# A change to a kernel

A Trainium2 kernel in raw Bass. Each change is traced through the code before it is run; then its result is given, and at the end why.

## The inputs

From the reference program:

~~~python
kernel_name = 'mk_early_fusion_embed_d1_tok_img512_r4_985651'
~~~

The reference program's inputs, by name, type and shape:

~~~text
x: float32 [4, 512, 64, 2]
x_txt: int32 [4, 77]
mask_BS_f1_0: float32 [4, 77]
L0_tok_w1: float32 [64, 8]
L0_tok_w2: float32 [64, 8]
L0_tok_w3: float32 [64, 64]
L0_tok_w4: float32 [64, 8]
L0_tok_w5: float32 [64, 8]
L0_tok_w6: float32 [64, 64]
L0_tok_w7: float32 [64, 8]
L0_tok_w8: float32 [64, 8]
L0_tok_w9: float32 [64, 64]
L0_tok_w10: float32 [64, 8]
L0_tok_w11: float32 [64, 8]
L0_tok_w12: float32 [64, 64]
L0_tok_alpha: float32 [1]
L0_tok_gamma: float32 [1]
L0_txt_item_emb: float32 [100001, 128]
L0_txt_pos_emb: float32 [200, 128]
L0_txt_Wq: float32 [4, 128, 128]
L0_txt_bq: float32 [4, 128]
L0_txt_Wk: float32 [4, 128, 128]
L0_txt_bk: float32 [4, 128]
L0_txt_Wv: float32 [4, 128, 128]
L0_txt_bv: float32 [4, 128]
L0_txt_Wo: float32 [4, 128, 128]
L0_txt_bo: float32 [4, 128]
L0_txt_ln1_g: float32 [4, 128]
L0_txt_ln1_b: float32 [4, 128]
L0_txt_ln2_g: float32 [4, 128]
L0_txt_ln2_b: float32 [4, 128]
L0_txt_W1: float32 [4, 128, 512]
L0_txt_b1: float32 [4, 512]
L0_txt_W2: float32 [4, 512, 128]
L0_txt_b2: float32 [4, 128]
L0_txt_lnf_g: float32 [128]
L0_txt_lnf_b: float32 [128]
L0_attn_W_q: float32 [128, 128]
L0_attn_W_k: float32 [128, 128]
L0_attn_W_v: float32 [512, 128]
L0_attn_W_out: float32 [128, 512]
L0_ffn_ln_g: float32 [128]
L0_ffn_ln_b: float32 [128]
L0_ffn_Wq: float32 [128, 128]
L0_ffn_Wk: float32 [128, 128]
L0_ffn_Wv: float32 [128, 128]
L0_ffn_Wo: float32 [128, 128]
L0_ffn_qn_g: float32 [64]
L0_ffn_kn_g: float32 [64]
L0_ffn_gate_W: float32 [128, 8]
L0_ffn_gate_b: float32 [8]
L0_ffn_W1: float32 [8, 128, 512]
L0_ffn_b1: float32 [8, 512]
L0_ffn_W2: float32 [8, 512, 128]
L0_ffn_b2: float32 [8, 128]
~~~

## The kernel

This version passes the check below. Parts that the changes do not touch are left out, as marked.

~~~python
from contextlib import ExitStack
import concourse.bass as bass
from concourse import mybir
F32 = mybir.dt.float32
F32R = mybir.dt.float32r
BF16 = mybir.dt.bfloat16
I32 = mybir.dt.int32
U32 = mybir.dt.uint32
ALU = mybir.AluOpType
ACT = mybir.ActivationFunctionType
AX = mybir.AxisListType
P = 128
BATCH, TOK, CH = 4, 512, 64
TXT = 77
D = 2 * CH
TT = TOK // P
TILES = TT + 1
T = TOK + TXT
ROWS = [P] * TT + [TXT]
NEG = -1.0e30
DQ = CH // 8
UNITS = 4 * TT
LAYERS, HEADS, HD, FF = 4, 8, 16, 512
# ... lines 24 to 43 left out
def fusion_kernel(nc, A, out):
    ctx = ExitStack()
    with ctx:
# ... lines 47 to 51 left out
        vec_txt = [("bq", LAYERS), ("bk", LAYERS), ("g1", LAYERS), ("c1", LAYERS), ("g2", LAYERS),
                   ("c2", LAYERS), ("b1", LAYERS * KT)]
# ... lines 54 to 73 left out
        bq4 = sb("bq4", [P, LAYERS])
        qkg = sb("qkg", [P, 1])
        mv_l = sb("mv_l", [P, TILES_ALL, 2])
        va_l = sb("va_l", [P, TILES_ALL])
        rs_l = sb("rs_l", [P, TILES_ALL])
        nb_l = sb("nb_l", [P, TILES_ALL])
        mv_f = sb("mv_f", [P, TILES_ALL, 2])
        va_f = sb("va_f", [P, TILES_ALL])
        vb_f = sb("vb_f", [P, TILES_ALL])
        rs_f = sb("rs_f", [P, TILES_ALL])
        nb_f = sb("nb_f", [P, TILES_ALL])
        minus = sb("minus", [P, 2 * TILES])
        st5 = sb("st5", [P, 2, TILES, 6])
        mv5 = sb("mv5", [P, 2 * TILES, 2])
        xn = sb("xn", [P, 2, TILES, D])
        sT = sb("sT", [P, 2, TP])
        w_lraw = sb("w_lraw", [P, 6, D])
        w_loraw = sb("w_loraw", [P, LH * LV])
        w_lT = sb("w_lT", [P, 6 * P])
        w_loT = sb("w_loT", [P, 4, D])
        ones = sb("ones", [P, T])
        causal01 = sb("causal01", [P, P])
        w_fqkv = sb("w_fqkv", [P, 3 * D])
        w_fo = sb("w_fo", [P, D])
        w_gate = sb("w_gate", [P, E])
        gb_r = sb("gb_r", [P, E])
        b2_e = sb("b2_e", [2 * E, D])
        identb = sb("identb", [P, P], BF16)
        causalb = sb("causalb", [P, P], BF16)
        w1_h = sb("w1_h", [P, E, EF], F32R)
        w1_l = sb("w1_l", [P, E, EF], F32R)
        w2_e = sb("w2_e", [P, E * EK, D])
        lg = sb("lg", [P, GT, E])
        lgm = sb("lgm", [P, GT])
        gate = sb("gate", [P, GT, E])
        txt_acc = sb("txt_acc", [P, len(TXT_ROWS), D])
        first_half = ExitStack()
        def sb1(name, shape, dt=F32):
            return first_half.enter_context(nc.sbuf_tensor(name, shape, dt))
        x_in = sb1("x_in", [P, TT, D])
        w_qk_in = sb1("w_qk_in", [P, 2, 4, DQ])
        w_qk = sb1("w_qk", [P, 2, 4, 32])
        low_sel = sb1("low_sel", [P, 2, 4])
        low_rows = sb1("low_rows", [P, 2])
        q_high = sb1("q_high", [P, TOK], F32R)
        k_high = sb1("k_high", [P, TOK], F32R)
        w_tv = sb1("w_tv", [P, 4 * CH])
# ... lines 121 to 126 stand in the diff
        nmax = sb1("nmax", [P, UNITS])
        psum_e = sb1("psum_e", [P, UNITS])
        rsum = sb1("rsum", [P, UNITS])
        intra = sb1("intra", [P, 2, CH])
        tx = sb1("tx", [TXT, BATCH, D])
        tx_res = sb1("tx_res", [TXT, BATCH, D])
        tx_n = sb1("tx_n", [TXT, BATCH, D])
        tx_st = sb1("tx_st", [TXT, BATCH, 6])
        tx_mv = sb1("tx_mv", [TXT, BATCH, 2])
        tx_ve = sb1("tx_ve", [TXT, BATCH])
        tx_rs = sb1("tx_rs", [TXT, BATCH])
        tok_idx = sb1("tok_idx", [TXT, BATCH], I32)
        pos = sb1("pos", [TXT, D])
        padrow = sb1("padrow", [TXT, BATCH, TXT])
        causal_t = sb1("causal_t", [TXT, TXT])
        tmask = sb1("tmask", [TXT, BATCH, TXT], BF16)
        w_q = sb1("w_q", [D, D])
        w_k = sb1("w_k", [D, D])
        w_v = sb1("w_v", [D, D])
        w_o = sb1("w_o", [D, D])
        w_1 = sb1("w_1", [D, FF])
        w_2 = sb1("w_2", [P, KT, D])
        bv_r = sb1("bv_r", [TXT, LAYERS, D])
        bo_r = sb1("bo_r", [TXT, LAYERS, D])
        b2_r = sb1("b2_r", [TXT, LAYERS, D])
        lnf_g = sb1("lnf_g", [TXT, D])
        lnf_b = sb1("lnf_b", [TXT, D])
        hT = sb1("hT", [P, SEQ4])
        tqT = sb1("tqT", [P, SEQ4])
        kbd = sb1("kbd", [P, BATCH, HEADS * TXT])
        tv = sb1("tv", [TXT, BATCH, HEADS, HD + 1])
        ts = sb1("ts", [TXT, BATCH, HEADS * TXT])
        tpT = sb1("tpT", [TXT, BATCH, HEADS * TXT])
        tnm = sb1("tnm", [TXT, BATCH, HEADS])
        trs = sb1("trs", [TXT, BATCH, HEADS])
        tctx = sb1("tctx", [TXT, BATCH, D])
        cT = sb1("cT", [P, SEQ4])
        gact = sb1("gact", [P, KT, SEQ4])
        w1_raw = sb1("w1_raw", [P, 2, EF])
        first_half.close()
        y_all = sb("y_all", [P, POS])
        y_h = sb("y_h", [P, POS], F32R)
        y_l = sb("y_l", [P, POS], F32R)
        linear_part = ExitStack()
        def sb2(name, shape, dt=F32):
            return linear_part.enter_context(nc.sbuf_tensor(name, shape, dt))
        lt1 = sb2("lt1", [P, 2, T])
        lt2 = sb2("lt2", [P, 2, T])
        lz = sb2("lz", [P, 2, TP])
        lq = sb2("lq", [P, 2, T])
        lk = sb2("lk", [P, 2, T])
        lv = sb2("lv", [P, 2, TILES, LH * LV])
        lktok = sb2("lktok", [P, 2, TT, P])
        lden = sb2("lden", [P, 2, TILES, LH])
        lrexp = sb2("lrexp", [P, 2, TILES, LH, LD])
        lqbd = sb2("lqbd", [P, 2, 2, P])
        la = sb2("la", [P, 2, LH, P])
        lo = sb2("lo", [P, 2, 4, P])
        lsbd = sb2("lsbd", [P, 2, LH * LV])
        linear_part.close()
        gate_parts = sb("gate_parts", [P, GT, 2, E], F32R)
        w2_h = sb("w2_h", [P, E * EK, D], F32R)
        w2_l = sb("w2_l", [P, E * EK, D], F32R)
        gate_sel = sb("gate_sel", [2 * E, E, P], F32R)
        attention_part = ExitStack()
        def sb3(name, shape, dt=F32):
            return attention_part.enter_context(nc.sbuf_tensor(name, shape, dt))
        CHUNKS = [(0, 3), (3, TILES)]
        BANK_LQ, BANK_LTXT, BANK_LK, BANK_LV = 0, 1, 2, 3
        COL_LK, COL_LQ = P, 2 * P
        TILE_ORDER = [3, 4, 2, 1, 0]
        FU = 2 * FH * TILES
        qkv = sb3("qkv", [P, 2, TILES, 3 * D])
        sq = sb3("sq", [P, 2, TILES, 2 * D])
        ss = sb3("ss", [P, 2, TILES, 2 * FH])
        ssr = sb3("ssr", [P, 2, TILES, 2 * FH])
        fq = sb3("fq", [P, 2, T])
        fk = sb3("fk", [P, 2, T])
        fp = sb3("fp", [P, 2, T])
        fpn = sb3("fpn", [P, 2, T])
        fpT = sb3("fpT", [P, 2, 512])
        fnm = sb3("fnm", [P, FU])
        fsum = sb3("fsum", [P, FU])
        frs = sb3("frs", [P, FU])
        foT = sb3("foT", [P, 2, T])
        attention_part.close()
        hid = sb("hid", [P, 4, TOK])
        hid_h = sb("hid_h", [P, 2, EK, TOK], F32R)
        hid_l = sb("hid_l", [P, 2, EK, TOK], F32R)
        gated = sb("gated", [P, 2, TOK])
        acc = sb("acc", [P, TOK])
        gateT = sb("gateT", [2 * E, TOK], F32R)
        gate_c = sb("gate_c", [P, 4, 2 * E])
        ps = ctx.enter_context(nc.psum_tensor("ps", [P, 8, 512], F32))
        psf = ps[:, :, :].rearrange("p b n -> p (b n)")
        def banks(first, width, rows_=P):
# ... lines 223 to 229 stand in the diff
                  tx_score tx_shift tx_exp tx_pt tx_pT tx_pv tx_ctx tx_ct tx_cT tx_o
                  tx_f1 tx_g tx_f2 seq_tok
                  block_params l_weights e_loaded e_high e_split l_wT l_wT_done
                  stat_tok rstd_lin stat_h rstd_h
                  la_norm la_normT la_hT la_qk la_min la_exp la_feat la_vfull la_vdone la_qz la_den la_rden la_rT la_q
                  la_ktps la_ktok la_qbd la_at la_masked la_ot la_lo la_state la_sbd la_y seq_tile lin_free
                  fa_xn fa_xT fa_hT fa_qkv fa_qkv_sb fa_ss fa_rs fa_norm fa_T fa_qT fa_kT fa_s fa_max fa_exp fa_pn
                  fa_pt fa_pT_act fa_pT_dve fa_o fa_oT y_ps y_done y_high y_split
                  g_ps g_shift g_exp g_chunk g_tps g_T b2_ps acc_init txt_moved w2_split
                  up up_done hid_split gate_ps down acc_used acc_done y_turned chunk_done stored""").split():
            S[n] = sem(n)
        AT_NORM1, AT_TURN1, AT_PROJECT = 1, 2, 3
        AT_SCORES = [4, 5, 6, 7]
        AT_TURN = [5, 6, 7, 8]
        AT_VALUES = [6, 7, 8, 9]
        AT_CTX_TURN, AT_OUT, AT_NORM2, AT_TURN2, AT_UP, AT_DOWN = 10, 11, 12, 15, 16, 17
        AT_SPLIT = 13
        HALF = HEADS * TXT // 2
        BANK_XT, BANK_Q, BANK_K, BANK_V = 0, 1, 0, 2
        BANK_S, BANK_T, BANK_O = 0, 2, 3
        BANK_TX = 4
        BANK_TV, BANK_TQ, BANK_TK = 5, 6, 7
        BANK_TY, BANK_TPT, BANK_TC = 5, 6, 7
        BANKS_UP = [5, 6, 7, 4]
        block = ctx.enter_context(nc.Block())
        def nth(turn, per_turn, k):
            return turn * per_turn + k
        def add_bias(pool, rows_, l):
            pool.tensor_tensor(tx_res[:, :, :], tx[:, :, :],
                               rows_[:, bass.ds(l, 1), :].broadcast_to([TXT, BATCH, D]), ALU.add).then_inc(S["tx_resid"], 1)
        @block.sync
        def _(sp):
            tokw = [("w1", 0, 0), ("w4", 0, 1), ("w7", 1, 2), ("w10", 1, 3)]
            tokk = [("w2", 0, 0), ("w5", 1, 1), ("w8", 1, 2), ("w11", 0, 3)]
            tokv = [("w3", 0, 0), ("w6", 1, 1), ("w9", 1, 2), ("w12", 0, 3)]
            sp.dma_start(x_in[:, :, :], A["x"][0].rearrange("(t p) c s -> p t (c s)", p=P)).then_inc(S["x_loaded"], 16)
            sp.dma_start(tok_idx[:, :], A["x_txt"].rearrange("b s -> s b"), allow_slow_non_contiguous=True).then_inc(S["txt_ids"], 16)
            sp.wait_ge(S["const_pool"], 1)
            for name, chan, a in tokw:
                sp.dma_start(w_qk_in[chan:D:2, 0, a, :], A[f"L0_tok_{name}"]).then_inc(S["qk_weights"], 16)
            for name, chan, a in tokk:
                sp.dma_start(w_qk_in[chan:D:2, 1, a, :], A[f"L0_tok_{name}"]).then_inc(S["qk_weights"], 16)
            for name, chan, a in tokv:
                sp.dma_start(w_tv[chan:D:2, CH * a:CH * (a + 1)], A[f"L0_tok_{name}"]).then_inc(S["qk_weights"], 16)
            def param(dst, src):
                sp.dma_start(dst, src).then_inc(S["params"], 16)
            param(mix[:, 0:1], A["L0_tok_alpha"].partition_broadcast(P))
            param(mix[:, 1:2], A["L0_tok_gamma"].partition_broadcast(P))
            for n, src in (("bq", "txt_bq"), ("bk", "txt_bk"), ("g1", "txt_ln1_g"), ("c1", "txt_ln1_b"),
                           ("g2", "txt_ln2_g"), ("c2", "txt_ln2_b")):
                param(vrow[VEC[n]:VEC[n] + LAYERS, :], A[f"L0_{src}"])
            param(vrow[VEC["b1"]:VEC["b1"] + LAYERS * KT, :], A["L0_txt_b1"].rearrange("l (j p) -> (l j) p", p=P))
# ... lines 282 to 310 left out
            with sp.Fori(1, BATCH) as b:
                sp.wait_ge(S["proj_full"], nth(b, 5, -4))
# ... lines 313 to 340 left out
            for b in range(BATCH):
                sp.wait_ge(S["chunk_done"], b + 1)
                sp.dma_start(out[b, 0:TOK, :].rearrange("(t p) c -> p t c", p=P), seq[:, TILES * b:TILES * b + TT, :]).then_inc(S["stored"], 16)
            sp.wait_ge(S["chunk_done"], BATCH + 1)
            for b, r0, tile_, p0, n in TXT_PIECES:
                sp.dma_start(out[b, TOK + r0:TOK + r0 + n, :], txt_acc[p0:p0 + n, tile_, :]).then_inc(S["stored"], 16)
            sp.wait_ge(S["stored"], 16 * (BATCH + len(TXT_PIECES)))
        @block.gpsimd
        def _(pool):
            pool.memset(w_qk_in[:, :, :, :], 0.0)
            pool.memset(w_tv[:, :], 0.0)
            pool.memset(ident[:, :], 0.0)
            pool.drain().then_inc(S["const_pool"], 1)
            pool.affine_select(out=ident[:, :], in_=ident[:, :], compare_op=ALU.not_equal, fill=1.0,
                               base=0, pattern=[[-1, P]], channel_multiplier=1)
            pool.memset(w_qk[:, :, :, :], 0.0)
            pool.memset(low_sel[:, :, :], -1.0)
            pool.drain()
            for k, low in enumerate((2 * DQ, DQ)):
                pool.affine_select(out=low_sel[:, k, :], in_=low_sel[:, k, :], compare_op=ALU.is_ge, fill=0.0,
                                   base=-low, pattern=[[-32, 4]], channel_multiplier=1)
            pool.drain()
            for k, low in enumerate((2 * DQ, DQ)):
                pool.affine_select(out=low_sel[:, k, :], in_=low_sel[:, k, :], compare_op=ALU.is_gt, fill=0.0,
                                   base=low + DQ, pattern=[[32, 4]], channel_multiplier=-1)
            pool.drain().then_inc(S["const_pool"], 1)
            pool.memset(neghalf[:, :], -0.5)
            pool.memset(eps[:, :], 1e-5)
            pool.memset(tiny[:, :], 1e-12)
            pool.memset(minus[:, :], -1.0)
            pool.memset(hmask[:, :], 1.0)
            pool.memset(causal_t[:, :], 0.0)
            pool.memset(identb[:, :], 0.0)
            pool.memset(causalb[:, :], 0.0)
            pool.wait_ge(S["txt_ids"], 16)
            for b in range(BATCH):
                pool.indirect_dma_start(
                    out=tx[:, b, :], out_offset=None, in_=A["L0_txt_item_emb"],
                    in_offset=bass.IndirectOffsetOnAxis(ap=tok_idx[:, b:b + 1].bitcast(U32), axis=0),
                ).then_inc(S["txt_embed"], 16)
            pool.memset(ones[:, :], 1.0)
            pool.memset(causal01[:, :], 1.0)
            pool.memset(sT[:, :, :], 0.0)
            pool.drain()
            pool.affine_select(out=causal_t[:, :], in_=causal_t[:, :], compare_op=ALU.is_ge, fill=NEG,
                               base=0, pattern=[[-1, TXT]], channel_multiplier=1)
            pool.affine_select(out=identb[:, :], in_=identb[:, :], compare_op=ALU.not_equal, fill=1.0,
                               base=0, pattern=[[-1, P]], channel_multiplier=1)
            pool.affine_select(out=causalb[:, :], in_=causalb[:, :], compare_op=ALU.is_ge, fill=NEG,
                               base=0, pattern=[[-1, P]], channel_multiplier=1)
            pool.affine_select(out=causal01[:, :], in_=causal01[:, :], compare_op=ALU.is_ge, fill=0.0,
                               base=0, pattern=[[1, P]], channel_multiplier=-1)
            pool.affine_select(out=hmask[:, :], in_=hmask[:, :], compare_op=ALU.is_ge, fill=0.0,
                               base=0, pattern=[[-HD, HEADS]], channel_multiplier=1)
            pool.drain()
# ... lines 396 to 401 stand in the diff
                pool.drain()
                pool.tensor_tensor(tx_rs[:, :], tx_ve[:, :], neghalf[0:TXT, 0:BATCH], ALU.pow).then_inc(S["tx_rstd"], 1)
            def deviations(tiles, n):
                pool.tensor_tensor(va_l[:, tiles], mv_l[:, tiles, 1], eps[:, 0:n], ALU.add)
                pool.tensor_tensor(nb_l[:, tiles], mv_l[:, tiles, 0], minus[:, 0:n], ALU.mult)
                pool.drain()
                pool.tensor_tensor(rs_l[:, tiles], va_l[:, tiles], neghalf[:, 0:n], ALU.pow)
                pool.drain()
                pool.tensor_tensor(nb_l[:, tiles], nb_l[:, tiles], rs_l[:, tiles], ALU.mult).then_inc(S["rstd_lin"], 1)
# ... lines 411 to 427 stand in the diff
                for i in range(TILES):
                    for s in range(2):
                        if i == 0:
                            pool.wait_ge(S["la_q"], nth(p, 2, s + 1))
                        else:
                            pool.wait_ge(S["la_at"], nth(p, 2 * TILES, 2 * i + s - 1))
                        r = ROWS[i]
                        pool.tensor_tensor(lqbd[:, s, :, 0:r], lq[:, s, i * P:i * P + r].unsqueeze(1).broadcast_to([P, 2, r]),
                                           hpair[:, :].unsqueeze(2).broadcast_to([P, 2, r]), ALU.mult).then_inc(S["la_qbd"], 1)
                pool.wait_ge(S["stat_h"], nth(p, 1, 1))
                tiles = bass.ds(p * 2 * TILES, 2 * TILES)
                pool.tensor_tensor(va_f[:, tiles], mv_f[:, tiles, 1], eps[:, 0:2 * TILES], ALU.add)
                pool.drain()
                pool.tensor_tensor(rs_f[:, tiles], va_f[:, tiles], neghalf[:, 0:2 * TILES], ALU.pow)
                pool.drain()
                pool.tensor_tensor(vb_f[:, tiles], rs_f[:, tiles], rs_f[:, tiles], ALU.mult)
                pool.drain()
                pool.tensor_tensor(vb_f[:, tiles], vb_f[:, tiles], mv_f[:, tiles, 1], ALU.mult)
                pool.drain()
                pool.tensor_tensor(vb_f[:, tiles], vb_f[:, tiles], eps[:, 0:2 * TILES], ALU.add)
                pool.drain()
                pool.tensor_tensor(va_f[:, tiles], vb_f[:, tiles], neghalf[:, 0:2 * TILES], ALU.pow)
                pool.drain()
                pool.tensor_tensor(rs_f[:, tiles], rs_f[:, tiles], va_f[:, tiles], ALU.mult)
                pool.tensor_tensor(nb_f[:, tiles], mv_f[:, tiles, 0], minus[:, 0:2 * TILES], ALU.mult)
                pool.drain()
                pool.tensor_tensor(nb_f[:, tiles], nb_f[:, tiles], rs_f[:, tiles], ALU.mult).then_inc(S["rstd_h"], 1)
            pool.wait_ge(S["block_params"], 16 * (8 + E))
            with pool.Fori(0, PAIRS) as p:
                for g, (t0, t1) in enumerate(CHUNKS):
                    for s in range(2):
                        pool.wait_ge(S["fa_ss"], nth(p, 2 * TILES, 2 * (t1 - 1) + s + 1))
                        pool.tensor_tensor(ss[:, s, t0:t1, :], ss[:, s, t0:t1, :], tiny[:, 0:4 * (t1 - t0)].rearrange("p (t h) -> p t h", h=4), ALU.add)
                        pool.drain()
                        pool.tensor_tensor(ssr[:, s, t0:t1, :], ss[:, s, t0:t1, :], neghalf[:, 0:4 * (t1 - t0)].rearrange("p (t h) -> p t h", h=4), ALU.pow).then_inc(S["fa_rs"], 1)
                half = bass.ds(p * (E * EK // 2), E * EK // 2)
                pool.tensor_copy(w2_h[:, half, :], w2_e[:, half, :])
                pool.drain()
                pool.tensor_tensor(w2_l[:, half, :], w2_e[:, half, :], w2_h[:, half, :].bitcast(F32), ALU.subtract).then_inc(S["w2_split"], 1)
                for s in range(2):
                    pool.wait_ge(S["y_high"], nth(p, 2, s + 1))
                    for cols in (bass.ds((2 * p + s) * TOK, TOK), bass.ds(BATCH * TOK + (2 * p + s) * TXT, TXT)):
                        op = pool.tensor_tensor(y_l[:, cols], y_all[:, cols], y_h[:, cols].bitcast(F32), ALU.subtract)
                    op.then_inc(S["y_split"], 1)
        @block.tensor
        def _(pe):
            def transpose(dst, src, rows_in):
                return pe.transpose(dst, src, ident[0:rows_in, 0:rows_in])
            def tok_turn_x(b):
                pe.wait_ge(S["x_loaded"], nth(b, 16, 16))
                for t in range(TT):
                    mm = transpose(ps[:, BANK_XT, t * P:(t + 1) * P], x_in[:, t, :], P)
                mm.then_inc(S["proj_full"], 1)
            def tok_project_qk(b):
                pe.wait_ge(S["xT_ready"], nth(b, 1, 1))
                for k, bank in enumerate((BANK_Q, BANK_K)):
                    pe.matmul(ps[:, bank, :], w_qk[:, k, :, :].rearrange("p a r -> p (a r)"), xT[:, :], start=True, stop=True).then_inc(S["proj_full"], 1)
            def tok_project_v(b):
                pe.wait_ge(S["out_done"], nth(b, UNITS, 1))
                for half in range(2):
                    for t in range(2):
                        tile_ = 2 * half + t
                        mm = pe.matmul(ps[:, BANK_V + half, t * 256:(t + 1) * 256], xT[:, tile_ * P:(tile_ + 1) * P],
                                       w_tv[:, :], start=True, stop=True)
                    mm.then_inc(S["proj_full"], 1)
            def tok_scores(b, n):
# ... lines 494 to 504 stand in the diff
                    pe.wait_ge(S["va_ready"], nth(b, 1, 1))
                    pe.wait_ge(S["vb_ready"], nth(b, 1, 1))
                else:
                    pe.wait_ge(S["probT_ready"], nth(b, UNITS, n))
                for j in range(TT):
                    mm = transpose(ps[:, BANK_T, j * P:(j + 1) * P], prob[:, n % 2, j * P:(j + 1) * P], P)
                mm.then_inc(S["probT_full"], 1)
            def tok_values(b, n):
                a = n % 4
# ... lines 514 to 521 stand in the diff
                for b in range(BATCH):
                    mm = transpose(ps[:, BANK_TX, b * TXT:(b + 1) * TXT], tx_n[:, b, :], TXT)
                mm.then_inc(S["tx_normT"], 1)
            def txt_project(l):
                pe.wait_ge(S["tx_hT"], nth(l, 2, 1))
                pe.wait_ge(S["wk_loaded"], nth(l, 16, 16))
                pe.matmul(ps[:, BANK_TK, 0:SEQ4], w_k[:, :], hT[:, :], start=True, stop=True).then_inc(S["tx_k"], 1)
                pe.wait_ge(S["wq_loaded"], nth(l, 16, 16))
                pe.matmul(ps[:, BANK_TQ, 0:SEQ4], w_q[:, :], hT[:, :], start=True, stop=True).then_inc(S["tx_q"], 1)
                pe.wait_ge(S["wv_loaded"], nth(l, 16, 16))
                for b in range(BATCH):
                    mm = pe.matmul(ps[0:TXT, BANK_TV, b * D:(b + 1) * D], hT[:, b * TXT:(b + 1) * TXT], w_v[:, :], start=True, stop=True)
                mm.then_inc(S["tx_v"], 1)
            def txt_scores(l, b):
                if b == 0:
                    pe.wait_ge(S["tx_qs"], nth(l, 1, 1))
                    pe.wait_ge(S["tx_vs"], nth(l, 1, 1))
                else:
                    pe.wait_ge(S["tx_shift"], nth(l, BATCH, b))
                pe.wait_ge(S["tx_kbd"], nth(l, BATCH, b + 1))
                for g in range(2):
                    pe.matmul(ps[0:TXT, BANK_TX + g, 0:HALF], tqT[:, b * TXT:(b + 1) * TXT],
                              kbd[:, b, g * HALF:(g + 1) * HALF], start=True, stop=False)
                    mm = pe.matmul(ps[0:TXT, BANK_TX + g, 0:HALF], identb[0:TXT, 0:TXT],
                                   tmask[:, b, :].unsqueeze(1).broadcast_to([TXT, HEADS // 2, TXT]), start=False, stop=True)
                mm.then_inc(S["tx_score"], 1)
            def txt_turn_probs(l, b, g):
                pe.wait_ge(S["tx_exp"], nth(l, BATCH, b + 1))
                if 2 * b + g >= 1:
                    pe.wait_ge(S["tx_pT"], nth(l, 2 * BATCH, 2 * b + g))
                for k in range(HEADS // 2):
                    h = g * HEADS // 2 + k
                    mm = transpose(ps[0:TXT, BANK_TPT, k * TXT:(k + 1) * TXT], ts[:, b, h * TXT:(h + 1) * TXT], TXT)
                mm.then_inc(S["tx_pt"], 1)
            def txt_values(l, b):
                pe.wait_ge(S["tx_pT"], nth(l, 2 * BATCH, 2 * b + 2))
                if b == 0:
                    pe.wait_ge(S["tx_kbd"], nth(l, BATCH, BATCH))
                else:
                    pe.wait_ge(S["tx_ctx"], nth(l, BATCH, b))
                for h in range(HEADS):
                    mm = pe.matmul(ps[0:TXT, BANK_TC, h * (HD + 1):(h + 1) * (HD + 1)],
                                   tpT[:, b, h * TXT:(h + 1) * TXT], tv[:, b, h, :], start=True, stop=True)
                mm.then_inc(S["tx_pv"], 1)
            def txt_turn_ctx(l):
                pe.wait_ge(S["tx_ctx"], nth(l, BATCH, BATCH))
                pe.wait_ge(S["tx_shift"], nth(l, BATCH, BATCH))
# ... lines 569 to 590 left out
            def first_loop_turn(t, last=False):
                tok_project_v(t)
                for n in range(UNITS + 2):
# ... lines 594 to 609 left out
                    if n == UNITS and not last:
# ... lines 611 to 615 left out
                    if n == UNITS + 1 and not last:
# ... lines 617 to 633 left out
            with pe.Fori(0, BATCH - 1) as t:
                first_loop_turn(t)
            first_loop_turn(BATCH - 1, last=True)
# ... lines 637 to 644 left out
            pe.wait_ge(S["tx_norm"], 2 * LAYERS + 1)
# ... lines 646 to 655 left out
            PAIR_ROWS = P // 4
            def la_scores(p, s, i):
# ... lines 658 to 661 left out
                for g in range(4):
                    rows_ = slice(g * PAIR_ROWS, (g + 1) * PAIR_ROWS)
                    mm = pe.matmul(ps[0:r, BA + g, 0:2 * r], lk[rows_, s, i * P:i * P + r],
                                   lqbd[rows_, s, :, 0:r], start=True, stop=True)
# ... lines 666 to 681 left out
            def la_state(p, s, i):
                if i >= 1:
                    pe.wait_ge(S["la_sbd"], nth(p, 2 * TT, 2 * (i - 1) + s + 1))
                for g in range(4):
                    rows_ = slice(g * PAIR_ROWS, (g + 1) * PAIR_ROWS)
                    mm = pe.matmul(ps[rows_, BS + s, 0:2 * LV], lktok[:, s, i, rows_], lv[:, s, i, 2 * g * LV:2 * (g + 1) * LV],
# ... lines 688 to 696 left out
            with pe.Fori(0, PAIRS) as p:
# ... lines 698 to 702 left out
                for s in range(2):
                    pe.wait_ge(S["la_hT"], nth(p, 4, s + 1))
                    for w, bank in ((w_key, BANK_LK), (w_query, BANK_LQ)):
                        pe.matmul(ps[:, 4 * s + bank, :], w, sT[:, s, 0:TOK], start=True, stop=True).then_inc(S["la_qk"], 1)
                for i in range(TILES):
# ... lines 708 to 715 left out
                    if i == 3:
                        for s in range(2):
                            pe.wait_ge(S["la_hT"], nth(p, 4, s + 3))
                            for w, col in ((w_key, COL_LK), (w_query, COL_LQ)):
                                pe.matmul(ps[:, 4 * s + BANK_LTXT, col:col + TXT], w, sT[:, s, TOK:T], start=True, stop=True).then_inc(S["la_qk"], 1)
# ... lines 721 to 793 left out
            with pe.Fori(0, PAIRS) as p:
# ... lines 795 to 866 left out
                    turn_back(c - 1, [P] * TT)
                up(1)
                pe.wait_ge(S["g_T"], nth(c, 1, 1))
                pe.matmul(ps[:, 4, 0:width], b2_e[:, :], gateT[:, 0:width].bitcast(F32), start=True, stop=True).then_inc(S["b2_ps"], 1)
                if not first:
                    pe.wait_ge(S["chunk_done"], c)
                gates(0)
                down(0)
                for e in range(1, E):
                    if e < E - 1:
                        up(e + 1)
                    if e == 1:
                        pe.wait_ge(S["acc_init"], nth(c, 1, 1))
                    gates(e)
                    down(e)
            def turn_back(c, rows):
                pe.wait_ge(S["acc_done"], nth(c, 1, 1))
                for i, r in enumerate(rows):
                    mm = transpose(ps[0:r, 5, i * P:(i + 1) * P], acc[:, i * P:i * P + r], P)
                mm.then_inc(S["y_turned"], 1)
            experts(0, [P] * TT, slice(0, TOK), first=True)
            with pe.Fori(1, BATCH) as c:
                experts(c, [P] * TT, bass.ds(c * TOK, TOK))
            experts(BATCH, TXT_ROWS, slice(BATCH * TOK, POS))
            turn_back(BATCH, TXT_ROWS)
        @block.vector
        def _(dve):
            def one(buffer, k):
                return buffer[:, bass.ds(k, 1), :].rearrange("p a d -> p (a d)")
            def seq_at(k):
                return one(seq, k)
            dve.sem_inc(S["out_done"], 1)
            dve.sem_inc(S["lin_free"], 2)
            dve.memset(tv[:, :, :, HD:HD + 1], 1.0)
            dve.memset(seq[:, :, :], 0.0)
            def tok_queries_keys(b):
                for k, (dst, high, bank, ready) in enumerate(((qT, q_high, BANK_Q, "q_ready"), (kT, k_high, BANK_K, "k_ready"))):
                    dve.wait_ge(S["qk_high"], nth(b, 2, k + 1))
                    dve.scalar_tensor_tensor(dst[:, :], high[:, :].bitcast(F32), low_rows[:, k:k + 1], ps[:, bank, :],
                                             ALU.mult, ALU.add).then_inc(S[ready], 1)
            def tok_max(b, n):
                dve.wait_ge(S["score_full"], nth(b, UNITS, n + 1))
                dve.tensor_reduce(nmax[:, n:n + 1], ps[:, n % 2, :], AX.X, ALU.max, negate=True).then_inc(S["max_ready"], 1)
            def tok_rsum(b, n):
                dve.wait_ge(S["prob_ready"], nth(b, UNITS, n + 1))
                dve.reciprocal(rsum[:, n:n + 1], psum_e[:, n:n + 1])
            def tok_out(b, n):
# ... lines 914 to 920 stand in the diff
                    dst = seq[:, bass.ds(b * TILES + i, 1), s * CH:(s + 1) * CH]
                    dve.scalar_tensor_tensor(dst, o.unsqueeze(1), rsum[:, n:n + 1], intra[:, s, :].unsqueeze(1), ALU.mult, ALU.add).then_inc(S["out_done"], 1)
            def norm_stats(l, k):
                for b in range(BATCH):
                    dve.bn_stats(tx_st[:, b, :], tx[:, b, :])
                dve.drain()
                for b in range(BATCH):
                    mm = dve.bn_aggr(tx_mv[:, b, :], tx_st[:, b, :])
                mm.then_inc(S["tx_stat"], 1)
            def normalise(l, k):
                dve.wait_ge(S["tx_rstd"], nth(l, 2, k))
                for b in range(BATCH):
                    mm = dve.tensor_scalar(tx_n[:, b, :], tx[:, b, :], tx_mv[:, b, 0:1], tx_rs[:, b:b + 1], ALU.subtract, ALU.mult)
                mm.then_inc(S["tx_norm"], 1)
            def scale_turned(l, k, g, c):
                dve.wait_ge(S["tx_normT"], nth(l, 2, k))
                dve.tensor_scalar(hT[:, :], ps[:, BANK_TX, 0:SEQ4], vcol[:, bass.ds(VEC[g] + l, 1)], vcol[:, bass.ds(VEC[c] + l, 1)],
                                  ALU.mult, ALU.add).then_inc(S["tx_hT"], 1)
            def txt_kbd(l, b):
                dve.scalar_tensor_tensor(
                    kbd[:, b, :].rearrange("p (h t) -> p h t", h=HEADS),
                    ps[:, BANK_TK, b * TXT:(b + 1) * TXT].unsqueeze(1).broadcast_to([P, HEADS, TXT]),
                    vcol[:, bass.ds(VEC["bk"] + l, 1)],
                    hmask[:, :].unsqueeze(2).broadcast_to([P, HEADS, TXT]), ALU.add, ALU.mult).then_inc(S["tx_kbd"], 1)
            def txt_vs(l):
                dve.wait_ge(S["tx_v"], nth(l, 1, 1))
                dve.wait_ge(S["params_later"], 16 * 5)
                for b in range(BATCH):
                    mm = dve.tensor_tensor(tv[:, b, :, 0:HD], ps[0:TXT, BANK_TV, b * D:(b + 1) * D].rearrange("p (h d) -> p h d", h=HEADS),
                                           bv_r[:, bass.ds(l, 1), :].rearrange("p a (h d) -> p (a h) d", h=HEADS), ALU.add)
                mm.then_inc(S["tx_vs"], 1)
            def txt_shift(l, b):
                dve.wait_ge(S["tx_score"], nth(l, BATCH, b + 1))
                scores = ps[0:TXT, BANK_TX:BANK_TX + 2, 0:HALF].rearrange("p g (h t) -> p g h t", t=TXT)
                dve.tensor_reduce(tnm[:, b, :].rearrange("p (g h) -> p g h", g=2), scores, AX.X, ALU.max, negate=True)
                dve.drain()
                dve.tensor_tensor(ts[:, b, :].rearrange("p (g h t) -> p g h t", g=2, h=HEADS // 2), scores,
                                  tnm[:, b, :].rearrange("p (g h) -> p g h", g=2).unsqueeze(3).broadcast_to([TXT, 2, HEADS // 2, TXT]),
                                  ALU.add).then_inc(S["tx_shift"], 1)
            def txt_context(l, b):
                dve.wait_ge(S["tx_pv"], nth(l, BATCH, b + 1))
                o = ps[0:TXT, BANK_TC, 0:HEADS * (HD + 1)].rearrange("p (h d) -> p h d", h=HEADS)
                dve.reciprocal(trs[:, b, :], o[:, :, HD])
                dve.drain()
                dve.tensor_tensor(tctx[:, b, :].rearrange("p (h d) -> p h d", h=HEADS), o[:, :, 0:HD],
                                  trs[:, b, :].unsqueeze(2).broadcast_to([TXT, HEADS, HD]), ALU.mult).then_inc(S["tx_ctx"], 1)
            def txt_residual(l, product, k):
# ... lines 968 to 973 left out
            def first_loop_turn(t, last=False):
                for n in range(UNITS + 2):
# ... lines 976 to 1005 left out
                    if n == UNITS + 1 and not last:
# ... lines 1007 to 1023 left out
            for part in range(3):
                cols = slice(part * DQ, (part + 1) * DQ)
                dve.tensor_scalar(w_qk[:, 0, :, cols], w_qk_in[:, 0, :, :], DQ ** -0.5, None, ALU.mult)
# ... lines 1027 to 1034 left out
            dve.tensor_scalar(padrow[:, :, :], padrow[:, :, :], 0.0, NEG, ALU.is_equal, ALU.mult)
            dve.drain()
            dve.tensor_tensor(tmask[:, :, :], padrow[:, :, :], causal_t[:, :].unsqueeze(1).broadcast_to([TXT, BATCH, TXT]), ALU.add)
            dve.tensor_scalar(bq4[:, :], vcol[:, VEC["bq"]:VEC["bq"] + LAYERS], HD ** -0.5, None, ALU.mult)
# ... lines 1039 to 1042 left out
            with dve.Fori(0, BATCH - 1) as t:
                first_loop_turn(t)
            first_loop_turn(BATCH - 1, last=True)
            normalise(LAYERS, 1)
            dve.drain()
            dve.tensor_tensor(tx_n[:, :, :], tx_n[:, :, :], lnf_g[:, :].unsqueeze(1).broadcast_to([TXT, BATCH, D]), ALU.mult)
# ... lines 1049 to 1058 left out
            def la_features(p, s, text):
                k0 = 4 * text + 2 * s
                cols = slice(TOK, T) if text else slice(0, TOK)
# ... lines 1062 to 1071 left out
            def la_running(p):
                dve.drain()
                for s in range(2):
                    dve.tensor_tensor_scan(lz[:, s, 0:T], ones[:, :], lk[:, s, :], 0.0, ALU.mult, ALU.add)
                dve.drain()
                for s in range(2):
                    dve.tensor_tensor(lz[:, s, 0:T], lz[:, s, 0:T], lq[:, s, :], ALU.mult).then_inc(S["la_qz"], 1)
# ... lines 1079 to 1086 left out
            def la_mask(p, s, i):
                r = ROWS[i]
                dve.wait_ge(S["la_at"], nth(p, 2 * TILES, 2 * i + s + 1))
                dve.tensor_tensor(la[0:r, s, :, 0:r].rearrange("p (g h) t -> p g h t", g=4),
                                  ps[0:r, 4:8, 0:2 * r].rearrange("p g (h t) -> p g h t", h=2),
                                  causal01[0:r, 0:r].unsqueeze(1).unsqueeze(1).broadcast_to([r, 4, 2, r]),
                                  ALU.mult).then_inc(S["la_masked"], 1)
            def la_keep_state(p, s, i):
                dve.wait_ge(S["la_state"], nth(p, 2 * TT, 2 * i + s + 1))
                dve.tensor_tensor(lsbd[:, s, :].rearrange("p (g h v) -> p g h v", g=4, h=2),
                                  ps[:, 2 + s, 0:2 * LV].rearrange("p (h v) -> p h v", h=2).unsqueeze(1).broadcast_to([P, 4, 2, LV]),
                                  hmask[:, :].rearrange("p (g h) -> p g h", g=4).unsqueeze(3).broadcast_to([P, 4, 2, LV]), ALU.mult).then_inc(S["la_sbd"], 1)
# ... lines 1099 to 1103 left out
            with dve.Fori(0, PAIRS) as p:
# ... lines 1105 to 1110 left out
                for s in range(2):
                    dve.wait_ge(S["la_rT"], nth(p, 2, s + 1))
                    dve.tensor_tensor(lq[:, s, :], banks(4 * s + 2, T), lq[:, s, :], ALU.mult).then_inc(S["la_q"], 1)
# ... lines 1114 to 1139 left out
            dve.scalar_tensor_tensor(qkg[:, :], vcol_f[:, VEC["qn"]:VEC["qn"] + 1], FD ** 0.5,
                                     vcol_f[:, VEC["kn"]:VEC["kn"] + 1], ALU.mult, ALU.mult)
# ... lines 1142 to 1148 left out
            def scale(p, n):
# ... lines 1150 to 1156 left out
                dve.tensor_scalar(fpn[0:r, s, 0:width], fp[0:r, s, 0:width], frs[0:r, n:n + 1], None, ALU.mult).then_inc(S["fa_pn"], 1)
# ... lines 1158 to 1168 left out
            with dve.Fori(0, PAIRS) as p:
                for s in range(2):
                    dve.wait_ge(S["fa_xT"], nth(p, 2, s + 1))
                    dve.tensor_scalar(sT[:, s, 0:T], banks(4 * s, T), vcol_f[:, VEC["fg"]:VEC["fg"] + 1],
                                      vcol_f[:, VEC["fc"]:VEC["fc"] + 1], ALU.mult, ALU.add).then_inc(S["fa_hT"], 1)
                def lengths(i):
                    for s in range(2):
                        dve.wait_ge(S["fa_qkv_sb"], nth(p, 2 * TILES, 2 * i + s + 1))
                        dve.tensor_tensor(sq[:, s, i, :], qkv[:, s, i, 0:2 * D], qkv[:, s, i, 0:2 * D], ALU.mult)
# ... lines 1178 to 1182 left out
                for g, (t0, t1) in enumerate(CHUNKS):
                    for s in range(2):
                        dve.wait_ge(S["fa_rs"], nth(p, 4, 2 * g + s + 1))
                        qk4 = qkv[:, s, t0:t1, 0:2 * D].rearrange("p t (h d) -> p t h d", d=FD)
                        dve.tensor_tensor(qk4, qk4, ssr[:, s, t0:t1, :].unsqueeze(3).broadcast_to([P, t1 - t0, 2 * FH, FD]), ALU.mult).then_inc(S["fa_norm"], 1)
                for s in range(2):
                    dve.wait_ge(S["fa_T"], nth(p, 4, 2 * s + 1))
                    dve.tensor_scalar(fq[:, s, :], banks(4 * s, T), qkg[:, 0:1], None, ALU.mult).then_inc(S["fa_qT"], 1)
# ... lines 1191 to 1197 left out
                for s in range(2):
                    dve.wait_ge(S["y_done"], nth(p, 2, s + 3))
                    for cols in (bass.ds((2 * p + s) * TOK, TOK), bass.ds(BATCH * TOK + (2 * p + s) * TXT, TXT)):
# ... lines 1201 to 1205 left out
            for rows_, t0, t1 in ((P, 0, GT - 1), (TXT_ROWS[-1], GT - 1, GT)):
                dve.tensor_tensor(lg[0:rows_, t0:t1, :], ps[0:rows_, 7, t0 * E:t1 * E].rearrange("p (t e) -> p t e", e=E),
                                  gb_r[0:rows_, :].unsqueeze(1).broadcast_to([rows_, t1 - t0, E]), ALU.add)
# ... lines 1209 to 1217 left out
            dve.tensor_tensor(gate[:, :, :], lg[:, :, :], lgm[:, :].unsqueeze(2).broadcast_to([P, GT, E]), ALU.mult)
# ... lines 1219 to 1233 left out
            def experts(c, rows, first=False):
# ... lines 1235 to 1240 left out
                def gated_product(e):
# ... lines 1242 to 1245 left out
                    dve.tensor_tensor(gated[:, e % 2, 0:width], ps[:, 4 + (e + 1) % 2, 0:width], gated[:, e % 2, 0:width], ALU.mult).then_inc(S["acc_used"], 1)
# ... lines 1247 to 1274 left out
            with dve.Fori(1, BATCH) as c:
# ... lines 1276 to 1280 left out
        def _(act):
# ... lines 1282 to 1287 left out
            def tok_probT(b, n):
                act.wait_ge(S["probT_full"], nth(b, UNITS, n + 1))
                act.activation(probT[:, n % 2, :], ps[:, BANK_T, :], ACT.Copy).then_inc(S["probT_ready"], 1)
# ... lines 1291 to 1301 left out
            def tok_xT(b):
                act.wait_ge(S["proj_full"], nth(b, 5, 1))
                act.activation(xT[:, :], ps[:, BANK_XT, :], ACT.Copy).then_inc(S["xT_ready"], 1)
            def tok_high(b):
                for k, (high, bank) in enumerate(((q_high, BANK_Q), (k_high, BANK_K))):
                    act.wait_ge(S["proj_full"], nth(b, 5, k + 2))
                    act.activation(high[:, :], ps[:, bank, :], ACT.Copy).then_inc(S["qk_high"], 1)
            def first_loop_turn(t, last=False):
                act.wait_ge(S["proj_full"], nth(t, 5, 4))
                act.activation(v_tok[:, 0:2, :], ps[:, BANK_V, :], ACT.Copy).then_inc(S["va_ready"], 1)
                act.wait_ge(S["proj_full"], nth(t, 5, 5))
                act.activation(v_tok[:, 2:4, :], ps[:, BANK_V + 1, :], ACT.Copy).then_inc(S["vb_ready"], 1)
                for n in range(UNITS + 2):
# ... lines 1315 to 1324 left out
                    if n == UNITS and not last:
# ... lines 1326 to 1334 left out
                    if n == UNITS + 1 and not last:
# ... lines 1336 to 1339 left out
            with act.Fori(0, BATCH - 1) as t:
                first_loop_turn(t)
            first_loop_turn(BATCH - 1, last=True)
# ... lines 1343 to 1353 left out
            with act.Fori(0, PAIRS) as p:
# ... lines 1355 to 1357 left out
                for s in range(2):
                    act.wait_ge(S["la_normT"], nth(p, 4, s + 1))
                    act.activation(sT[:, s, 0:TOK], ps[:, 4 * s, :], ACT.Copy).then_inc(S["la_hT"], 1)
                def exps(s, text):
                    cols = slice(TOK, T) if text else slice(0, TOK)
# ... lines 1363 to 1376 left out
                for s in range(2):
                    act.wait_ge(S["la_normT"], nth(p, 4, s + 3))
                    act.activation(sT[:, s, TOK:T], ps[:, 4 * s + BANK_LTXT, 0:TXT], ACT.Copy).then_inc(S["la_hT"], 1)
# ... lines 1380 to 1419 left out
            with act.Fori(0, PAIRS) as p:
# ... lines 1421 to 1437 left out
                for s in range(2):
                    act.wait_ge(S["y_ps"], nth(p, 2, s + 1))
                    act.activation(y_all[:, bass.ds((2 * p + s) * TOK, TOK)], ps[:, 4 * s, :], ACT.Copy)
                    act.activation(y_all[:, bass.ds(BATCH * TOK + (2 * p + s) * TXT, TXT)], ps[:, 4 * s + 1, 0:TXT], ACT.Copy).then_inc(S["y_done"], 1)
# ... lines 1442 to 1454 left out
            with act.Fori(0, BATCH) as c:
                experts(c, TOK)
# ... lines 1457 to 1472 left out
~~~

## The check

Each version is built for the chip and then run in the instruction-level simulator with its race detector on. The run must end, and the outputs must be finite and agree with the reference within bounds. A version can fail by a data race, a semaphore race, a deadlock, NaN or inf, wrong values, a read of memory that it has not written, or a refusal by the build. The simulator fills memory that was never written with NaN and refuses most reads of bytes that still belong to an earlier tile.

## Change 1, to the kernel above

~~~diff
--- before.py
+++ after.py
@@ -121,6 +121,7 @@
         xT = sb1("xT", [P, TOK])
         qT = sb1("qT", [P, TOK], F32R)
         kT = sb1("kT", [P, TOK], F32R)
+        k_strips = sb1("k_strips", [P, 4, TOK], F32R)
         v_tok = sb1("v_tok", [P, TT, 4 * CH])
         prob = sb1("prob", [P, 2, TOK])
         probT = sb1("probT", [P, 2, TOK])
@@ -223,7 +224,7 @@
             return psf[0:rows_, first * 512:first * 512 + width]
         S = {}
         for n in ("""const_pool x_loaded qk_weights qk_repeated qk_high params txt_ids txt_embed params_later setup_psum setup_done
-                  proj_full xT_ready q_ready k_ready va_ready vb_ready
+                  proj_full xT_ready q_ready k_ready k_strip va_ready vb_ready
                   score_full max_ready prob_ready probT_full probT_ready out_full out_done
                   wq_loaded wk_loaded wv_loaded wo_loaded w1_loaded w2_loaded
                   tx_stat tx_rstd tx_resid tx_norm tx_normT tx_hT tx_k tx_q tx_v tx_kbd tx_qs tx_vs
@@ -396,6 +397,16 @@
             pool.affine_select(out=hmask[:, :], in_=hmask[:, :], compare_op=ALU.is_gt, fill=0.0,
                                base=HD, pattern=[[HD, HEADS]], channel_multiplier=-1)
             pool.drain().then_inc(S["const_pool"], 1)
+            pool.memset(k_strips[:, :, :].bitcast(F32), 0.0)
+            pool.drain()
+            def strip_keys(b):
+                pool.drain()
+                pool.wait_ge(S["k_ready"], nth(b, 1, 1))
+                for a in range(4):
+                    rows_ = slice(32 * a, 32 * a + 32)
+                    pool.tensor_tensor(k_strips[rows_, a, :], kT[rows_, :].bitcast(F32), ones[rows_, 0:TOK], ALU.mult).then_inc(S["k_strip"], 1)
+                pool.drain()
+            strip_keys(0)
             def rstd_txt(turn, k):
                 pool.wait_ge(S["tx_stat"], nth(turn, 2, k))
                 pool.tensor_tensor(tx_ve[:, :], tx_mv[:, :, 1], eps[0:TXT, 0:BATCH], ALU.add)
@@ -411,17 +422,22 @@
             pool.wait_ge(S["setup_done"], 1)
             pool.wait_ge(S["params_later"], 16 * 5)
             rstd_txt(0, 1)
-            with pool.Fori(0, LAYERS) as l:
+            def layer(l, last=False):
                 add_bias(pool, bo_r, l)
                 rstd_txt(l, 2)
                 add_bias(pool, b2_r, l)
                 pool.wait_ge(S["e_high"], nth(l, 1, 1))
                 experts = bass.ds(2 * l, 2)
                 pool.tensor_tensor(w1_l[:, experts, :], w1_raw[:, :, :], w1_h[:, experts, :].bitcast(F32), ALU.subtract).then_inc(S["e_split"], 1)
+                if not last:
+                    strip_keys(l + 1)
                 pool.wait_ge(S["stat_tok"], nth(l, 1, 1))
                 tiles = bass.ds(l * TILES, TT)
                 deviations(tiles, TT)
                 rstd_txt(l, 3)
+            with pool.Fori(0, LAYERS - 1) as l:
+                layer(l)
+            layer(LAYERS - 1, last=True)
             pool.wait_ge(S["stat_tok"], BATCH + 1)
             deviations(slice(TT, TILES_ALL, TILES), BATCH)
             with pool.Fori(0, PAIRS) as p:
@@ -494,11 +510,11 @@
                 i, a = divmod(n, 4)
                 if n == 0:
                     pe.wait_ge(S["q_ready"], nth(b, 1, 1))
-                    pe.wait_ge(S["k_ready"], nth(b, 1, 1))
+                if n < 4:
+                    pe.wait_ge(S["k_strip"], nth(b, 4, n + 1))
                 if n >= 2:
                     pe.wait_ge(S["prob_ready"], nth(b, UNITS, n - 1))
-                rows_ = slice(32 * a, 32 * a + 3 * DQ)
-                pe.matmul(ps[:, BANK_S + n % 2, :], qT[rows_, i * P:(i + 1) * P], kT[rows_, :], start=True, stop=True).then_inc(S["score_full"], 1)
+                pe.matmul(ps[:, BANK_S + n % 2, :], qT[:, i * P:(i + 1) * P], k_strips[:, a, :], start=True, stop=True).then_inc(S["score_full"], 1)
             def tok_turn(b, n):
                 pe.wait_ge(S["prob_ready"], nth(b, UNITS, n + 1))
                 if n == 0:
@@ -514,8 +530,8 @@
                 pe.wait_ge(S["probT_ready"], nth(b, UNITS, n + 1))
                 pe.wait_ge(S["out_done"], nth(b, UNITS, n + 1))
                 for j in range(TT):
-                    mm = pe.matmul(ps[:, BANK_O, 0:2 * CH], probT[:, n % 2, j * P:(j + 1) * P],
-                                   v_tok[:, j, a // 2 * 2 * CH:(a // 2 + 1) * 2 * CH], start=(j == 0), stop=(j == TT - 1))
+                    mm = pe.matmul(ps[:, BANK_O, 0:CH], probT[:, n % 2, j * P:(j + 1) * P],
+                                   v_tok[:, j, a * CH:(a + 1) * CH], start=(j == 0), stop=(j == TT - 1))
                 mm.then_inc(S["out_full"], 1)
             def txt_turn_norm(l, k):
                 pe.wait_ge(S["tx_norm"], nth(l, 2, k))
@@ -914,7 +930,7 @@
                 i, a = divmod(n, 4)
                 s = a // 2
                 dve.wait_ge(S["out_full"], nth(b, UNITS, n + 1))
-                o = ps[:, BANK_O, a % 2 * CH:(a % 2 + 1) * CH]
+                o = ps[:, BANK_O, 0:CH]
                 if a % 2 == 0:
                     dve.tensor_scalar(intra[:, s, :], o, rsum[:, n:n + 1], mix[:, s:s + 1], ALU.mult, ALU.mult).then_inc(S["out_done"], 1)
                 else:
~~~

### Trace

1. Hunks in order.
 - New SBUF tensor `k_strips` [P, 4, TOK] F32R, 4*512*4 = 8192 bytes per partition, in `first_half`.
 - New semaphore `k_strip`.
 - Pool setup: memset of `k_strips`, `strip_keys`, and a call `strip_keys(0)`.
 - Pool layer loop becomes `layer`, with `strip_keys(l + 1)` after `e_split`. Trips 0 to 2 run in `Fori`, and trip 3 is peeled.
 - PE scores: the wait on `k_ready` becomes `k_strip`, and the matmul contracts 128 rows of `qT` and `k_strips[:, a, :]`.
 - PE values: output 64 columns of BANK_O, operand `v_tok[:, j, a*CH:(a+1)*CH]`.
 - DVE `tok_out`: reads BANK_O columns 0:CH.

2. Space. The growth is 8 KiB. E, EF, TP and several tensors are in left-out lines, so a total cannot be formed. The visible persistent and first-half tensors come to roughly 185 KB with EF = 512, below about 208 KiB. Nothing printed points to an overflow.

3. Does the shift create a bad alias? Tensors after `kT` in `first_half` move up by 8192 bytes. The later tenants are `y_all`, `lt1` and so on, of which `y_all` is filled by ACT after `y_ps` and `lqbd` by Pool after `la_q`. `k_strips` itself is read last by PE in batch 3. The linear writers work on text and token results that PE and DVE produce after those reads. Some linear lines are left out, but the printed chain runs through `stat_tok`, `rstd_lin` and the `la_*` semaphores, all downstream of the last scores.

4. Do the extra contracted rows change the sum? Before, rows 32a to 32a+23 were used. Now strip a holds 32 rows of `kT`, and the other 96 rows are zero from the memset. Rows 24 to 31 of a strip come from `w_qk` columns 24 to 31. `pool.memset(w_qk[:, :, :, :], 0.0)` zeroes them, and the three DVE parts write columns 0 to 23 only (DQ = 8). So PSUM there is 0, the high copy is 0, and `low_rows` is a finite selector: 0*low + 0 = 0. All 128 rows of `qT` are written by `dst[:, :]`, hence finite, and finite times 0 adds nothing. The value is unchanged.

5. Are the new operands legal? GpSimd reads `kT` and `ones` in SBUF at the same start partition and writes SBUF, with no PSUM operand. Multiplying by 1.0 leaves already rounded F32R values alone. The memset is written through `.bitcast(F32)` onto an F32R tensor that feeds a matmul. Zeros have the same bits in either form, but whether the builder demands an F32R producer is not stated by the Trainium skill, so this remains a residual risk. The matmul is K=128, M=128, N=512: one PSUM bank of 2 KiB, with both operands F32R.

6. Who writes `k_strips` before the first read? The memset is followed by `pool.drain()`, and `strip_keys` opens with another drain. `ones` was memset earlier and drained. Then `wait_ge(k_ready, 1)` orders DVE's `kT` write before Pool's reads. Unit n=0 waits `k_strip >= 1`, n=1 waits 2, n=2 waits 3, n=3 waits 4, and unit n < 4 reads strip a = n. Unit 4 rereads strip 0 later on the same PE queue. For b=1 the waits are 5 to 8, and for b=3 they are 13 to 16. Pool increments 4 per batch over four batches, 16 in all. The counts agree.

7. Can the second strip's increment arrive before the first's? The strips use different Q7 cores (partitions 0-31 against 32-63). The Trainium skill's GPSIMD page says a Pool instruction completes only when all eight cores signal, idle ones included, and each core starts instruction N+1 after its share of N. Core 0 cannot signal strip 1 before finishing strip 0, so value n+1 does mean strips 0 to n have landed.

8. WAR on `k_strips`: `strip_keys(1)` overwrites what scores of batch 0 read. It waits `k_ready >= 2`. That comes from DVE after `qk_high`, from ACT after `proj_full` of the batch 1 projections. The next projection's first output bank is BANK_Q = 1, which the scores also use. The printed branch `n == UNITS + 1 and not last` is the site of the next projection, with its body left out. If the projection is there, it follows unit 15's score on PE, and the Trainium skill's tensor-engine page states that MATMULs complete in program order. The chain therefore orders the overwrite.

9. WAR on `kT`: Pool now reads it instead of PE. DVE's batch b+1 write follows PE's projection, which follows scores that waited `k_strip` 4b+4, incremented after Pool's reads. That orders it too.

10. What did the removed `k_ready` wait protect? PSUM bank 0 holds the K projection that DVE reads before PE's unit 0 overwrites it. Pool increments `k_strip` only after `k_ready`, so PE still has the edge. `k_high` is covered likewise, and `q_ready` stays for bank 1.

11. Deadlock at the start? Pool blocks in `strip_keys(0)` until `k_ready` 1. That needs `ident`, `low_sel`, `w_qk` and `w_qk_in`, all set before, and the third `const_pool` increment precedes the new code. After it Pool owes `setup_done`'s follower and `rstd_txt(0, 1)`. DVE needs the latter for `normalise(0, 1)`, and `AT_NORM1 = 1` puts that inside the turn, after the initial queries and keys. The exact setup lines are left out, so this rests on that placement.

12. Deadlock in a middle trip, l=1? Before the new block Pool has done `rstd_txt(1, 2)`, `add_bias` for b2 and `e_split`. It then waits `k_ready >= 3`, made by DVE at the end of turn 1. Still owed by Pool are `rstd_lin` and `rstd_txt(1, 3)`, giving `tx_rstd` = 5. `normalise(2, 1)` waits for exactly 5, at slot 1 of turn 2. DVE therefore reaches the keys without it. `stat_tok` comes from DVE and does not wait for Pool. PE's unit 0 of turn 2 needs `k_strip` 9, which Pool supplies before either owed item. No cycle appears. In the last trip, `last=True` skips the block, matching no fifth batch.

13. Values: before, unit a wrote 128 columns from (a//2)*128 and DVE took half a%2, that is v columns (a//2)*128 + (a%2)*64 = 64a. Now it takes 64a directly. For a=3 both give 192 to 255. The `start`/`stop` flags run over j as before, and `out_done` still guards BANK_O.

14. Weighing: no fault was found. The riskiest new access is Pool's overwrite of `k_strips` while PE may still read, closed by `pool.wait_ge(S["k_ready"], nth(b, 1, 1))` behind PE's in-order projections. The remaining doubts are the F32 memset feeding an F32R matmul, and the left-out DVE setup order. The forecast is a pass.

Verdict before the run: it passes the check (chance of passing: 75 in 100).

### Result

The version passed the check. It also gave the right result on a Trainium2 chip.

## Why change 1 passed

A near version failed with a data race:

~~~text
RaceCondition: Serialization hazard (Pool instruction with Q7 core 0 reading SBUF partitions 32-47 then Pool instruction with Q7 core 2 reading SBUF partitions 32-47): the earlier instruction is Pool instruction #39 and engine Pool is only synchronized with Pool instructions through #37 when the current instruction issues; two Q7 cores both reading, or both writing, the same 16 SBUF partitions at the same time can corrupt data and hang the Pool engine (seen on trn2 hardware). Make the Pool engine wait for the earlier instruction's completion before it issues the current one.
Earlier instruction:
[cut]
~~~

From that version to this one:

~~~diff
--- before.py
+++ after.py
@@ -401,8 +401,10 @@
             pool.drain()
             def strip_keys(b):
+                pool.drain()
                 pool.wait_ge(S["k_ready"], nth(b, 1, 1))
                 for a in range(4):
                     rows_ = slice(32 * a, 32 * a + 32)
-                    pool.tensor_copy(k_strips[rows_, a, :], kT[rows_, :].bitcast(F32)).then_inc(S["k_strip"], 1)
+                    pool.tensor_tensor(k_strips[rows_, a, :], kT[rows_, :].bitcast(F32), ones[rows_, 0:TOK], ALU.mult).then_inc(S["k_strip"], 1)
+                pool.drain()
             strip_keys(0)
             def rstd_txt(turn, k):
~~~

The easiest break was on Pool itself. Strips a = 1, 2, 3 start at partitions 32, 64, 96. A Pool compute instruction counts its Q7 cores from the operand's start partition, so strip 1 gives partitions 32-47 to core 0. An instruction starting at partition 0 gives them to core 2. The GPSIMD skill page says consecutive Pool instructions are no barrier between cores. The message supplies the deciding rule: two cores both reading, or both writing, the same 16 partitions can corrupt data and hang Pool.

The near version's message names core 0, then core 2, both reading partitions 32-47, with #39 earlier and Pool synchronised only through #37. It fits strip 1's `kT` read, then likely the first operation of `rstd_txt(0, 1)`, which covers 77 rows from partition 0; the message is cut before naming instructions.

Here the closing `pool.drain()` after the strip loop separates the strips from whatever follows. The opening one separates them from earlier start-0 work, such as the `w1_l` subtraction inside `layer`. Strips do not clash with each other: their partitions are disjoint. The printed Pool compute instructions before this change all start at partition 0, so the core map never shifted.

The same diff also replaces `tensor_copy` by `tensor_tensor`; what that swap alone does is not run.

The trace in hindsight. No step decided this hazard: step 6 credits the opening drain only with the memset, and the closing drain is never examined. Step 14's riskiest access, the overwrite of `k_strips`, is a real edge but not the one the near version broke.

Step 7 is false: "The strips use different Q7 cores". Each 32-row strip uses cores 0 and 1, counted from its own start. Its count still stands, since those two cores take strips in order.

Steps 2, 3, 8, 11 and 12 lean partly on left-out lines, and step 4 does for the key half of `w_qk`. The result settles the F32 memset doubt of step 5 and the start-up order doubt of step 11.

To carry over. When Pool work is split into instructions starting at partitions such as 32, 64 or 96, map each one's Q7 cores from its own start partition, and check for a drain or completion wait between it and Pool instructions that give the same partitions to other cores.
